# A change to a kernel

A Trainium2 kernel in raw Bass. Each change is traced through the code before it is run; then its result is given, and at the end why.

## The inputs

From the reference program:

~~~python
kernel_name = 'mk_seq_preln_d2_jaxref_r4_515e0a'
~~~

The reference program's inputs, by name, type and shape:

~~~text
L0_attn_x: float32 [4, 1024, 256]
L0_attn_W_in: float32 [256, 1024]
L0_attn_W_A: float32 [512, 16]
L0_attn_W_B: float32 [512, 16]
L0_attn_W_C: float32 [512, 16]
L0_attn_W_out: float32 [512, 256]
L0_attn_norm_w: float32 [512]
L0_ffn_gate_w: float32 [8, 256]
L0_ffn_gate_b: float32 [8]
L0_ffn_w1: float32 [8, 256, 512]
L0_ffn_b1: float32 [8, 512]
L0_ffn_w2: float32 [8, 512, 256]
L0_ffn_b2: float32 [8, 256]
L1_attn_W_qkv: float32 [768, 256]
L1_attn_W_o: float32 [256, 256]
L1_ffn_Wr: float32 [256, 16]
L1_ffn_Wg: float32 [16, 256, 128]
L1_ffn_Wu: float32 [16, 256, 128]
L1_ffn_Wd: float32 [16, 128, 256]
L1_ffn_Sg: float32 [256, 256]
L1_ffn_Su: float32 [256, 256]
L1_ffn_Sd: float32 [256, 256]
~~~

## The kernel

This version passes the check below. Parts that the changes do not touch are left out, as marked.

~~~python
import concourse.bass as bass
from concourse import mybir
from contextlib import ExitStack
FP32 = mybir.dt.float32
FP32R = mybir.dt.float32r
BF16 = mybir.dt.bfloat16
U32 = mybir.dt.uint32
ALU = mybir.AluOpType
ACT = mybir.ActivationFunctionType
AXX = mybir.AxisListType.X
P = 128
H = P // 2
BATCH, SEQ, DM = 4, 1024, 256
TOK = BATCH * SEQ
NT = TOK // P
TPB = SEQ // P
# ... lines 17 to 112 left out
def front(nc, sb, pb, sem, c, x_in, w_in_dram, w_abc_dram, w_out_dram, norm_w_dram, x1_dram, w_gate_dram, gate_b_dram,
          gathered, kept, E, fetch):
    ident, mhalf, one, neg_one, causal4 = c["ident"], c["mhalf"], c["one"], c["neg_one"], c["causal4"]
    B4, C = BATCH, TPB
# ... lines 117 to 164 left out
    r_token = sb("r_token", [P, C, B4, 2])
# ... lines 166 to 237 left out
    def of_chunk(tile, ch):
        return tile[:].rearrange("p (b k) i -> p b k i", k=C)[:, :, ch, :]
    def live(ch):
        return 0 <= ch < C
    with nc.Block(no_gpsimd_drain=True) as block:
        @block.sync
        def _(sp):
# ... lines 245 to 264 left out
            for ch in range(C):
                store(ch)
                if ch + 3 < C:
# ... lines 268 to 275 left out
            for s in range(2):
                sp.wait_ge(x1_stored[s], 16 * (C // 2))
            sp.wait_ge(padded, 32 * E)
        @block.gpsimd
        def _(pool):
# ... lines 281 to 316 left out
            nc.gpsimd.iota(r_token[:], pattern=[[2 * P, C], [2 * SEQ, B4], [1, 2]], base=0, channel_multiplier=2,
# ... lines 318 to 322 left out
            for k in range(C + 3):
# ... lines 324 to 351 left out
            for s in range(2):
                pool.wait_ge(scattered[s], 32 * B4 * (C // 2))
        @block.vector
        def _(dve):
# ... lines 356 to 420 left out
                dve.wait_ge(st_done, q + 1)
                nc.vector.scalar_tensor_tensor(out=state[:], in0=state[:], scalar=decay[:, q % 2:q % 2 + 1],
                                               in1=ps_s[:].rearrange("p b t -> p (b t)"), op0=ALU.mult,
                                               op1=ALU.add).then_inc(state_ready, 1)
            def measure_x1(q, b):
                n = B4 * q + b
                r_norm_chain.at(n)
                dve.wait_ge(x1_ready, n + 1)
                r_norm_chain.link(nc.vector.bn_stats(r_stats[:, b, :], x1[:, q % 2, b, :]))
                r_norm_chain.step(nc.vector.bn_aggr(r_mean_var[:, b, :], r_stats[:, b, :]))
            def spread_x1(r):
                r_norm_chain.wait()
                nc.vector.tensor_scalar(r_var_eps[:], r_mean_var[:, :, 1], LN_EPS, None, ALU.add).then_inc(r_var_ready, 1)
            def normalise_x1(r, b):
                if b == 0:
                    dve.wait_ge(r_rstd_ready, r + 1)
                    wait(dve, scattered[r % 2], 32 * B4 * (r // 2))
                    nc.vector.tensor_copy(r_xn[:, r % 2, :, :, DM], r_token[:, r]).then_inc(r_placed, 1)
                nc.vector.tensor_scalar(r_xn[:, r % 2, b, :, 0:DM], x1[:, r % 2, b, :].unsqueeze(1).broadcast_to([P, 2, DM]), r_mean_var[:, b, 0:1],
                                        r_rstd[:, b:b + 1], ALU.subtract, ALU.mult).then_inc(r_xn_ready, 1)
            def sort(r):
                sort_chain.at(r)
                dve.wait_ge(logits_done, r + 1)
                nc.vector.tensor_tensor(logits[:], ps_logits, gate_b[:].unsqueeze(1).broadcast_to([P, B4, E]),
                                        ALU.add).then_inc(logits_taken, 1)
                dve.wait_ge(logits_taken, r + 1)
                for b in range(B4):
                    sort_chain.step(nc.vector.max(best[:, b, :], logits[:, b, :]))
                sort_chain.wait()
                wait(dve, exp_ready, r)
                nc.vector.tensor_tensor(shifted[:], best[:], best[:, :, 0:1].broadcast_to([P, B4, E]),
                                        ALU.subtract).then_inc(shifted_ready, 1)
            def choose(r):
                top_chain.at(r)
                for b in range(B4):
                    top_chain.step(nc.vector.max_index(best_at[:, b, :], best[:, b, :], logits[:, b, :]))
                top_chain.wait()
                top_chain.link(nc.vector.tensor_copy(best_f[:], best_at[:, :, 0:2]))
                top_chain.link(nc.vector.tensor_tensor(hot[:].rearrange("p b i e -> p (b i) e"),
                                                       experts[:].unsqueeze(1).broadcast_to([P, 2 * B4, E]),
                                                       best_f[:].rearrange("p b i -> p (b i)").unsqueeze(2).broadcast_to([P, 2 * B4, E]),
                                                       ALU.is_equal))
                wait(dve, rank_done, r)
                nc.vector.tensor_tensor(both[:, 0:B4], hot[:, :, 0, :], hot[:, :, 1, :], ALU.add).then_inc(both_ready, 1)
            def weights(r):
                soft_chain.at(r)
                dve.wait_ge(exp_ready, r + 1)
                soft_chain.link(nc.vector.reduce_sum(total[:], expd[:], AXX))
                soft_chain.link(nc.vector.reciprocal(inv[:], total[:]))
                nc.vector.tensor_tensor(of_chunk(prob_all, r), expd[:, :, 0:2], inv[:].unsqueeze(2).broadcast_to([P, B4, 2]),
                                        ALU.mult).then_inc(kept_ready, 1)
            def place(u):
                place_chain.at(u)
                dve.wait_ge(rank_done, u + 1)
                wait(dve, row_ready, 2 * u)
                nc.vector.tensor_tensor(row[:], free_row[:].unsqueeze(1).broadcast_to([P, B4, E]),
                                        ps_rank[:, 0:B4 * E].rearrange("p (b e) -> p b e", e=E), ALU.add).then_inc(row_ready, 1)
                dve.wait_ge(row_ready, 2 * u + 1)
                nc.vector.tensor_tensor(free_row[:], free_row[:], ps_rank[:, B4 * E:(B4 + 1) * E], ALU.add).then_inc(row_ready, 1)
                place_chain.link(nc.vector.tensor_tensor(hot_row[:], hot[:], row[:].unsqueeze(2).broadcast_to([P, B4, 2, E]), ALU.mult))
                place_chain.link(nc.vector.reduce_sum(pos_f[:], hot_row[:], AXX))
                wait(dve, scattered[u % 2], 32 * B4 * (u // 2))
                nc.vector.tensor_copy(pos[:, u % 2], pos_f[:]).then_inc(pos_ready, 1)
            measure_x(0)
            for b in range(B4):
                normalise_x(0, b)
            dve.wait_ge(w_out_loaded, 32)
            for j in range(KI):
                nc.vector.tensor_scalar(w_out[:, j, :], w_out[:, j, :], norm_w[:, j:j + 1], None, ALU.mult).then_inc(w_steps, 1)
            dve.wait_ge(c["ready"], 6)
            dve.wait_ge(zeroed, 8)
            dve.wait_ge(set_up, 11)
            dve.wait_ge(w_gate_loaded, 32)
            for k in range(C + 3):
                q, r, u = k - 1, k - 2, k - 3
                if live(q):
                    operands(q)
                if live(q - 1) and live(q):
                    update_state(q - 1)
                if live(r):
# ... lines 501 to 507 stand in the diff
                if live(q):
                    keep_scores(q)
                if live(r):
                    for b in range(B4):
# ... lines 512 to 518 stand in the diff
                if live(k + 1):
                    measure_x(k + 1)
                if live(q):
                    sum_squares(q, 1)
                if live(k + 1):
                    normalise_x(k + 1, 0)
                if live(q):
                    mean_square(q, 0)
                if live(k + 1):
                    normalise_x(k + 1, 1)
                if live(k):
                    gate(k, 3)
                if live(q):
                    add(q, 0)
# ... lines 533 to 539 stand in the diff
                    sum_squares(q, 2)
# ... lines 541 to 559 stand in the diff
            nc.vector.tensor_copy(pad_row[:], free_row[0:1, :]).then_inc(list_ready, 1)
            chain.link(nc.vector.tensor_tensor(count[:], free_row[:], region[:], ALU.subtract))
            chain.link(nc.vector.tensor_scalar(count_i[:], count[:], float(P - 1), None, ALU.add))
            chain.link(nc.vector.tensor_scalar(count_i[:], count_i[:], P.bit_length() - 1, None, ALU.logical_shift_right))
            chain.link(nc.vector.tensor_copy(n_tiles[:], count_i[:]))
            chain.step(nc.vector.tensor_scalar(room[:], n_tiles[:], -float(P), float(CAP), ALU.mult, ALU.add))
            chain.link(nc.vector.tensor_tensor_scan(end[:], one_e[:], n_tiles[:], 0.0, ALU.mult, ALU.add))
            chain.link(nc.vector.tensor_scalar(passed[:, 0], end[:], place_no[:], None, ALU.is_le))
            chain.link(nc.vector.tensor_tensor(passed[:, 1], passed[:, 0], room[:], ALU.mult))
            chain.link(nc.vector.reduce_sum(sums_of[:], passed[:], AXX))
            nc.vector.tensor_scalar(entry[:, 0:1], sums_of[:, 0:1], float(E - 1), None, ALU.min).then_inc(entry_ready, 1)
            nc.vector.scalar_tensor_tensor(out=entry[:, 1:2], in0=place_no[:], scalar=float(P), in1=sums_of[:, 1:2], op0=ALU.mult,
                                           op1=ALU.add).then_inc(entry_ready, 1)
            dve.wait_ge(list_done, 1)
            nc.vector.tensor_copy(tile_list[:], ps_list[0:1, :, 0:n_list]).then_inc(list_ready, 1)
            dve.wait_ge(kept_ready, C)
            dve.wait_ge(list_ready, 2)
        @block.scalar
        def _(act):
            def copy_x(k, b):
                n = B4 * k + b
                act.wait_ge(tx_done, n + 1)
                wait(act, xz_done, 2 * (n - 1))
                nc.scalar.activation(xnt[:, n % 2], ps_ta[:, 0:KD, :], ACT.Copy).then_inc(xnt_ready, 1)
            def gate_a(k, b):
                n = B4 * k + b
                act.wait_ge(xz_done, 2 * n + 1)
                wait(act, gated_ready, n - 1)
                nc.scalar.activation(sig_a[:, n % 2, :], ps_h[0][:], ACT.Sigmoid).then_inc(sig_ready, 1)
            def gate_z(k, b):
                n = B4 * k + b
                act.wait_ge(xz_done, 2 * n + 2)
                wait(act, xi_ready, n - 1)
                nc.scalar.activation(sig_z[:, n % 2, :], ps_h[1][:], ACT.Sigmoid).then_inc(sig_ready, 1)
            def copy_xi(k, b):
                n = B4 * k + b
                act.wait_ge(xit_done, n + 1)
                wait(act, abc_done, n - 1)
                nc.scalar.activation(xit[:, n % 2], ps_ta[:], ACT.Copy).then_inc(xit_ready, 1)
            def copy_abc(k, b):
                n = B4 * k + b
                act.wait_ge(abc_done, n + 1)
                wait(act, bx_ready, 5 * (k - 1))
                nc.scalar.activation(abc[:, k % 2, b, :], ps_abc, ACT.Copy).then_inc(abc_ready, 1)
            def exp_a(q):
                act.wait_ge(clipped, q + 1)
                wait(act, cum_done, q)
                nc.scalar.activation(ea[:, :, 0:NS], a_clip[:], ACT.Exp).then_inc(ea_ready, 1)
            def soften(u):
                act.wait_ge(shifted_ready, u + 1)
                wait(act, kept_ready, u)
                nc.scalar.activation(expd[:], shifted[:], ACT.Exp).then_inc(exp_ready, 1)
            def exp_sums(q):
                act.wait_ge(cum_done, q + 1)
                wait(act, bx_ready, 5 * q)
                wait(act, state_ready, q - 1)
                nc.scalar.activation(e_inv[:].rearrange("p b n -> p (b n)"), ps_cum[:, 0:S4], ACT.Exp,
                                     scale=-1.0).then_inc(exps_ready, 1)
                nc.scalar.activation(e_all[:].rearrange("p i b n -> p (i b n)"), ps_cum[:, S4:5 * S4],
                                     ACT.Exp).then_inc(exps_ready, 1)
                nc.scalar.activation(decay[:, q % 2:q % 2 + 1], ps_cum[:, 5 * S4:5 * S4 + 1], ACT.Exp).then_inc(exps_ready, 1)
            def copy_bxt(q):
                act.wait_ge(bxt_done, q + 1)
                wait(act, s_done, q)
                nc.scalar.activation(bxt[:], ps_tb[:, 0, :], ACT.Copy).then_inc(bxt_ready, 1)
            def copy_c0(q):
                act.wait_ge(c0_done, q + 1)
                nc.scalar.activation(c0t[:], ps_tb[:], ACT.Copy).then_inc(c0_ready, 1)
            def copy_c1(q):
                act.wait_ge(c1_done, q + 1)
                nc.scalar.activation(c1t[:], ps_tb[:, :, H:P], ACT.Copy).then_inc(c1_ready, 1)
            def copy_cp(q):
                act.wait_ge(cp_done, q + 1)
                wait(act, y_done, B4 * q)
                nc.scalar.activation(cpt[:], ps_tb[:], ACT.Copy).then_inc(cp_ready, 1)
            def take(q, b):
                n = B4 * q + b
                act.wait_ge(y_done, n + 1)
                wait(act, o_done, n - 1)
                nc.scalar.activation(ys[:, n % 2], ps_y[:], ACT.Copy).then_inc(ys_ready, 1)
# ... lines 640 to 647 left out
            for k in range(C + 3):
# ... lines 649 to 707 left out
        def _(pe):
# ... lines 709 to 826 left out
            def weigh(r, half):
                if half == 0:
                    pe.wait_ge(r_xnt_ready, 2 * r + 2)
                    if live(r + 2):
                        pe.wait_ge(abc_ready, B4 * (r + 2) + 2)
                    elif r + 2 == C:
                        pe.wait_ge(exps_ready, 3 * C)
                    else:
                        pe.wait_ge(logits_taken, r)
                elif live(r + 2):
                    pe.wait_ge(abc_ready, B4 * (r + 3))
                else:
                    wait(pe, row_ready, 2 * r)
                for b in range(half * 2, half * 2 + 2):
                    for kd in range(KD):
                        last = nc.tensor.matmul(ps_logits[:, b, :], r_xnt[:, kd, b, :], w_gate[:, kd, :],
                                                start=(kd == 0), stop=(kd == KD - 1))
                if half == 1:
                    last.then_inc(logits_done, 1)
            def rank(u):
                pe.wait_ge(both_ready, u + 1)
                if live(u + 3):
                    pe.wait_ge(abc_ready, B4 * (u + 3) + 2)
                elif u + 3 > C:
                    pe.wait_ge(logits_taken, u + 1)
                tiles = both[:].rearrange("p b e -> p (b e)")
                nc.tensor.matmul(ps_rank, earlier[:], tiles, start=True, stop=False)
                for j in range(1, B4 + 1):
                    last = nc.tensor.matmul(ps_rank[:, j * E:], all_ones[:], tiles[:, 0:(B4 + 1 - j) * E], start=False, stop=(j == B4))
                last.then_inc(rank_done, 1)
            pe.wait_ge(c["ready"], 6)
            turn_x(0, 0)
            pe.wait_ge(w_in_loaded, 16)
            for k in range(C + 3):
                q, r, u = k - 1, k - 2, k - 3
                if live(k):
                    go_in(k, 0, 0)
                if live(q):
                    turn_bx(q)
                if live(k):
                    turn_x(k, 1)
                    go_in(k, 0, 1)
                if live(q):
                    turn_c0(q)
                if live(k):
                    go_in(k, 1, 0)
                if live(q):
                    turn_c1(q)
                if live(k):
                    go_in(k, 1, 1)
                    turn_xi(k, 0)
                if live(q):
                    score(q)
                    turn_cp(q)
                if live(k):
                    turn_x(k, 2)
                    if k == 0:
                        pe.wait_ge(w_abc_loaded, 16)
                    states(k, 0)
                    go_in(k, 2, 0)
                if live(q):
                    if q == 0:
                        pe.wait_ge(w_steps, KI)
                    scan(q, 0)
                if live(k):
                    turn_xi(k, 1)
                    go_in(k, 2, 1)
                    turn_x(k, 3)
                if live(r):
                    turn_x1(r, 0)
                if live(q):
                    scan(q, 1)
                if live(k):
                    states(k, 1)
                if live(q):
                    go_out(q, 0)
                if live(r):
                    turn_x1(r, 1)
                if live(k):
                    go_in(k, 3, 0)
                    turn_xi(k, 2)
# ... lines 908 to 914 stand in the diff
                if live(k):
                    states(k, 2)
                if live(q):
                    go_out(q, 1)
                if live(k):
                    turn_xi(k, 3)
                if live(q):
                    scan(q, 3)
                if live(k):
# ... lines 924 to 931 stand in the diff
                    cumulate(k)
                if live(q):
                    go_out(q, 3)
                if live(q + 1) and live(q):
                    new_state(q)
            pe.wait_ge(entry_ready, 2)
            for i in range(2):
                last = nc.tensor.matmul(ps_list[0:1, i, :], entry[:, i:i + 1], ident[:], start=True, stop=True)
            last.then_inc(list_done, 1)
RING = 6
def run_experts(nc, sb, pb, sem, c, name, E, gathered, outputs, kept, up, down, weights, late, by_row=False):
    ident = c["ident"]
    n_list = 2 * NT + E - 1
    width, w_up, b_up = up
    blocks, w_down, b_down = down
    hidden = blocks * P
    relu = b_up is not None
    tiles = kept["tiles"]
    x_t = sb(name + "x_t", [P, RING, gathered.shape[1]])
    xt = sb(name + "xt", [P, 2, KD, P])
    h = sb(name + "h", [P, 2, hidden])
    ht = sb(name + "ht", [P, 2, blocks, P])
    y = sb(name + "y", [P, RING, DM])
    if by_row:
        place, spare = sb(name + "place", [P, n_list], U32), sb(name + "spare", [P, n_list])
        place_taken, spare_ready = sem(name + "place_taken"), sem(name + "spare_ready")
    if not relu:
        sig = sb(name + "sig", [P, 2, hidden])
        act_g = sb(name + "act_g", [P, 2, hidden])
    ps_x = pb(name + "ps_x", [P, KD, P])
    ps_h = [pb(f"{name}ps_h{s}", [P, width]) for s in range(2)]
    ps_ht = [pb(f"{name}ps_ht{s}", [P, blocks, P]) for s in range(2)]
    ps_y = [pb(f"{name}ps_y{s}", [P, DM]) for s in range(2)]
    x_loaded = [sem(f"{name}x_loaded{s}") for s in range(RING)]
    stored = [sem(f"{name}stored{s}") for s in range(RING)]
    xt_done, xt_ready, h_done, sig_ready, gated, h_ready, ht_done, ht_ready, y_done, y_ready = (sem(name + n) for n in (
        "xt_done", "xt_ready", "h_done", "sig_ready", "gated", "h_ready", "ht_done", "ht_ready", "y_done", "y_ready"))
    def entries(eng, t, what, top):
        n = min(4, n_list - t)
        return nc.values_load_multi_w_load_instructions(
            tiles[0:1, what, t:t + n], engines=[eng.engine], min_val=0, max_val=top,
            skip_runtime_bounds_check_because="every entry of the list is a minimum with this bound, or made from one")[1]
    def live(t):
        return 0 <= t < n_list
    with nc.Block(no_gpsimd_drain=True) as block:
        @block.sync
        def _(sp):
            row = {}
            def load(t):
                if t % 4 == 0:
                    row.update(enumerate(entries(sp, t, 1, E * CAP + (E - 1) * P), t))
                wait(sp, xt_done, t - RING + 1)
                if by_row:
                    wait(sp, place_taken, t - RING + 1)
                sp.dma_start(x_t[:, t % RING, :], gathered[bass.ds(row[t], P), :]).then_inc(x_loaded[t % RING], 16)
            for t in range(n_list):
                load(t)
        if by_row:
            @block.gpsimd
            def _(pool):
                def send(t):
                    pool.wait_ge(place_taken, t + 1)
                    pool.wait_ge(y_ready, t + 1)
                    nc.gpsimd.indirect_dma_start(out=outputs[:, :], out_offset=bass.IndirectOffsetOnAxis(ap=place[:, t:t + 1], axis=0),
                                                 in_=y[:, t % RING, :], in_offset=None).then_inc(stored[t % RING], 16)
                nc.gpsimd.iota(spare[:], pattern=[[P, n_list]], base=2 * TOK, channel_multiplier=1,
                               allow_small_or_imprecise_dtypes=True).then_inc(spare_ready, 1)
                for t in range(n_list):
                    send(t)
                for s in range(RING):
                    pool.wait_ge(stored[s], 16 * len(range(s, n_list, RING)))
        @block.tensor
        def _(pe):
            expert = {}
            def look_up(t):
                expert.update(enumerate(entries(pe, t, 0, E - 1), t))
            def turn_x(t):
                pe.wait_ge(x_loaded[t % RING], 16 * (t // RING) + 16)
                wait(pe, xt_ready, t)
                for j in range(KD):
# ... lines 1012 to 1034 left out
            pe.wait_ge(*weights)
# ... lines 1036 to 1047 left out
        def _(dve):
# ... lines 1049 to 1068 left out
            def take_place(t):
                dve.wait_ge(x_loaded[t % RING], 16 * (t // RING) + 16)
                nc.vector.tensor_tensor(place[:, t:t + 1], x_t[:, t % RING, DM:DM + 1], spare[:, t:t + 1], ALU.min).then_inc(place_taken, 1)
            dve.wait_ge(*weights)
# ... lines 1073 to 1113 left out
def run_wide_experts(nc, sb, pb, sem, c, E, gathered, outputs, kept, w1_dram, b1_turned, w_down, b_down, weights):
# ... lines 1115 to 1126 left out
    place, spare = sb("m0_place", [P, n_list], U32), sb("m0_spare", [P, n_list])
# ... lines 1128 to 1141 left out
    def live(t):
        return 0 <= t < n_list
    with nc.Block(no_gpsimd_drain=True) as block:
# ... lines 1145 to 1162 left out
        def _(pool):
            def send(t):
                pool.wait_ge(place_taken, t + 1)
                pool.wait_ge(y_ready, t + 1)
                nc.gpsimd.indirect_dma_start(out=outputs[:, :], out_offset=bass.IndirectOffsetOnAxis(ap=place[:, t:t + 1], axis=0),
# ... lines 1168 to 1175 left out
        def _(pe):
# ... lines 1177 to 1202 left out
            pe.wait_ge(*weights)
# ... lines 1204 to 1213 left out
        def _(dve):
# ... lines 1215 to 1226 left out
            def take_place(t):
                dve.wait_ge(x_loaded[t % RING], 16 * (t // RING) + 16)
                nc.vector.tensor_tensor(place[:, t:t + 1], x_t[:, t % RING, DM:DM + 1], spare[:, t:t + 1], ALU.min).then_inc(place_taken, 1)
            dve.wait_ge(*weights)
# ... lines 1231 to 1297 left out
    def live(g):
        return 0 <= g < groups
# ... lines 1300 to 1509 left out
def attention(nc, sb, pb, sem, c, q_first, k_first, first_loaded, qkt_dram, vs, total, heads_dram, inv_dram):
# ... lines 1511 to 1545 left out
    chunks, place, diagonals = [], {}, []
    for n, together in enumerate(order):
        pieces, col = [], 0
        for kc, h in together:
            q0, width = region[kc, h]
            pieces.append((kc, q0, col, width))
            place[kc, h] = (n, n * STC + col, q0)
# ... lines 1553 to 1595 left out
    def live(p):
        return 0 <= p < pairs
    with nc.Block(no_gpsimd_drain=True) as block:
# ... lines 1599 to 1709 left out
        def _(pe):
# ... lines 1711 to 1741 left out
            def average(p, r):
# ... lines 1743 to 1745 left out
                pe.wait_ge(exp_ready, NX * p + max(NST * head + place[kc, q0 // STC][0] + 1 for head, kc, q0, *_ in steps))
# ... lines 1747 to 1749 left out
                for g, (head, kc, q0, width, col) in enumerate(steps):
                    _, at, first = place[kc, q0 // STC]
# ... lines 1752 to 1784 left out
def back(nc, sb, pb, sem, c, E, heads_dram, inv_dram, res_dram, gathered, w_o_dram, w_gate_dram, total, xnt,
# ... lines 1786 to 1855 left out
    def live(g):
        return 0 <= g < NG
# ... lines 1858 to 1863 left out
    with nc.Block(no_gpsimd_drain=True) as block:
# ... lines 1865 to 1940 left out
        def _(dve):
# ... lines 1942 to 1972 left out
            def choose(g):
                tiles = range(g * G, (g + 1) * G)
                these = slice(g * G, (g + 1) * G)
                dve.wait_ge(logits_done, g + 1)
                nc.vector.tensor_copy(logits[:, these, :], ps_logits[g % 2]).then_inc(logits_taken, 1)
                top_chain.at(g)
                dve.wait_ge(logits_taken, g + 1)
                for t in tiles:
                    top_chain.step(nc.vector.max(best[:, t, :], logits[:, t, :]))
                top_chain.wait()
                for j, t in enumerate(tiles):
                    top_chain.step(nc.vector.max_index(best_at[:, j, :], best[:, t, :], logits[:, t, :]))
                top_chain.wait()
                top_chain.link(nc.vector.tensor_copy(best_all[:, these, :], best_at[:, :, 0:2]))
                top_chain.link(nc.vector.tensor_tensor(hot[:].rearrange("p j i e -> p (j i) e"),
                                                       experts[:].unsqueeze(1).broadcast_to([P, 2 * G, E]),
                                                       best_all[:, these, :].rearrange("p j i -> p (j i)").unsqueeze(2).broadcast_to([P, 2 * G, E]),
                                                       ALU.is_equal))
                wait(dve, rank_done, g)
                nc.vector.tensor_tensor(both[:, 0:G], hot[:, :, 0, :], hot[:, :, 1, :], ALU.add).then_inc(both_ready, 1)
# ... lines 1993 to 2004 left out
            def place(g):
                place_chain.at(g)
                dve.wait_ge(rank_done, g + 1)
                wait(dve, row_ready, 2 * g)
                nc.vector.tensor_tensor(row[:], free_row[:].unsqueeze(1).broadcast_to([P, G, E]),
                                        ps_rank[:, 0:G * E].rearrange("p (j e) -> p j e", e=E), ALU.add).then_inc(row_ready, 1)
                dve.wait_ge(row_ready, 2 * g + 1)
                nc.vector.tensor_tensor(free_row[:], free_row[:], ps_rank[:, G * E:(G + 1) * E], ALU.add).then_inc(row_ready, 1)
                place_chain.link(nc.vector.tensor_tensor(hot_row[:], hot[:], row[:].unsqueeze(2).broadcast_to([P, G, 2, E]), ALU.mult))
                place_chain.link(nc.vector.reduce_sum(pos_f_all[:, g * G:(g + 1) * G, :], hot_row[:], AXX))
                nc.vector.tensor_copy(pos[:, g * G:(g + 1) * G, :], pos_f_all[:, g * G:(g + 1) * G, :]).then_inc(pos_ready, 1)
# ... lines 2016 to 2018 left out
            for tick in range(NG + 3):
# ... lines 2020 to 2024 left out
                if live(tick - 3):
                    place(tick - 3)
                if adding(tick) is not None:
                    add_shared(adding(tick))
                if live(tick - 2):
                    choose(tick - 2)
# ... lines 2031 to 2092 left out
        def _(pe):
# ... lines 2094 to 2108 left out
            def weigh(g):
                pe.wait_ge(xt_ready, g + 1)
                wait(pe, logits_taken, g - 1)
                for j in range(G):
                    for kd in range(KD):
                        last = nc.tensor.matmul(ps_logits[g % 2][:, j, :], xnt[:, kd, (g * G + j) * P:(g * G + j + 1) * P], w_gate[:, kd, :],
                                                start=(kd == 0), stop=(kd == KD - 1))
                last.then_inc(logits_done, 1)
            def rank(g):
                pe.wait_ge(both_ready, g + 1)
                tiles = both[:].rearrange("p j e -> p (j e)")
                nc.tensor.matmul(ps_rank, earlier[:], tiles, start=True, stop=False)
                for j in range(1, G + 1):
                    last = nc.tensor.matmul(ps_rank[:, j * E:], all_ones[:], tiles[:, 0:(G + 1 - j) * E], start=False, stop=(j == G))
                last.then_inc(rank_done, 1)
# ... lines 2124 to 2145 left out
            for tick in range(NG + 3):
# ... lines 2147 to 2150 left out
                if live(tick - 3):
                    rank(tick - 3)
                if going_up(tick) is not None:
                    go_up(going_up(tick))
                if live(tick - 1):
                    if tick == 1:
                        pe.wait_ge(w_loaded, 16)
                    weigh(tick - 1)
# ... lines 2159 to 2164 left out
def finish(nc, sb, pb, sem, c, outputs, kept, total, xnt, weights, out_dram):
    w_up, w_down, w_loaded = weights
# ... lines 2167 to 2186 left out
    def live(k):
        return 0 <= k < NS
# ... lines 2189 to 2281 left out
def build(nc, x, w_in, w_abc, w_out, norm_w, gate_w, gate_b, w1, b1, w2, b2, w_qkv, w_o, rope, w_route, w_gu, w_d,
# ... lines 2283 to 2310 left out
    with ExitStack() as whole:
# ... lines 2312 to 2316 left out
        with ExitStack() as first:
# ... lines 2318 to 2322 left out
            with ExitStack() as weights:
                wsb = lambda n, s, d=FP32: weights.enter_context(nc.sbuf_tensor(n, s, d))
# ... lines 2325 to 2373 left out
def load_shared(eng, weights, sg, su, sd):
    w_up, w_down, loaded = weights
# ... lines 2376 to 2418 left out
~~~

## The check

Each version is built for the chip and then run in the instruction-level simulator with its race detector on. The run must end, and the outputs must be finite and agree with the reference within bounds. A version can fail by a data race, a semaphore race, a deadlock, NaN or inf, wrong values, a read of memory that it has not written, or a refusal by the build. The simulator fills memory that was never written with NaN and refuses most reads of bytes that still belong to an earlier tile.

## Change 1, to the kernel above

~~~diff
--- before.py
+++ after.py
@@ -501,7 +501,7 @@
                     spread_x1(r)
                 if live(k):
                     gate(k, 0)
-                if live(u):
+                if live(u) and u < C - 2:
                     choose(u)
                 if live(k):
                     gate(k, 1)
@@ -512,7 +512,7 @@
                         normalise_x1(r, b)
                 if live(k):
                     gate(k, 2)
-                if live(u):
+                if live(u) and u < C - 2:
                     weights(u)
                 if live(q):
                     sum_squares(q, 0)
@@ -533,7 +533,7 @@
                 if live(k + 1):
                     normalise_x(k + 1, 2)
                     normalise_x(k + 1, 3)
-                if live(u):
+                if live(u) and u < C - 2:
                     place(u)
                 if live(q):
                     measure_x1(q, 0)
@@ -541,19 +541,27 @@
                     mean_square(q, 1)
                     add(q, 1)
                     measure_x1(q, 1)
+                if k >= C and live(r):
+                    sort(r)
+                    choose(r)
                 if live(k):
                     clip(k)
                 if live(q):
                     sum_squares(q, 3)
                     mean_square(q, 2)
-                if live(r):
+                if live(r) and k < C:
                     sort(r)
                 if live(q):
                     add(q, 2)
                     mean_square(q, 3)
                     measure_x1(q, 2)
+                if k >= C and live(r):
+                    place(r)
+                if live(q):
                     add(q, 3)
                     measure_x1(q, 3)
+                if k >= C and live(r):
+                    weights(r)
             chain = Chain(dve, list_steps, 9)
             chain.at(0)
             dve.wait_ge(row_ready, 2 * C)
@@ -908,7 +916,9 @@
                     go_in(k, 3, 1)
                 if live(r):
                     weigh(r, 0)
-                if live(u):
+                if live(r) and k >= C:
+                    weigh(r, 1)
+                if live(u) and u < C - 2:
                     rank(u)
                 if live(q):
                     scan(q, 2)
@@ -924,8 +934,10 @@
                     states(k, 3)
                 if live(q):
                     go_out(q, 2)
-                if live(r):
+                if live(r) and k < C:
                     weigh(r, 1)
+                if live(r) and k >= C:
+                    rank(r)
                 if live(k + 1):
                     turn_x(k + 1, 0)
                 if live(k):
~~~

### Trace

1. Hunks in diff order, with `C = TPB = 1024 // 128 = 8`, `q = k-1`, `r = k-2`, `u = k-3`, and k running 0 to 10.
   - Vector, three hunks: `choose(u)`, `weights(u)` and `place(u)` now run only for `u < C - 2 = 6`. They touch `best_at`, `hot`, `both`, `prob_all`, `row`, `free_row` and `pos`, and the semaphores both_ready, kept_ready, row_ready and pos_ready.
   - Vector, fourth hunk: for `k >= C`, `sort(r); choose(r)` run after `measure_x1(q, 1)`. The old `sort(r)` is kept for `k < C`. `place(r)` comes after `measure_x1(q, 2)`, and `weights(r)` ends the trip. `add(q, 3)` and `measure_x1(q, 3)` get their own `if live(q)`.
   - Tensor, fifth hunk: for `k >= C`, `weigh(r, 1)` follows `weigh(r, 0)` directly. `rank(u)` is limited to `u < 6`.
   - Tensor, sixth hunk: the old `weigh(r, 1)` is kept for `k < C`, and `rank(r)` is added for `k >= C`. The banks are those of `ps_logits` and `ps_rank`.

2. Coverage of the routing steps.
   Trips k = 3 to 8 run u = 0 to 5. Trip k = 8 also runs r = 6, and k = 9 runs r = 7. At k = 10, r = 8 is not live, and u = 7 fails `u < 6`.
   Each of choose, weights and place therefore runs exactly once for 0 to 7, and sort and both halves of weigh likewise. rank runs for 0 to 5 through u and for 6 and 7 through r.
   The final `dve.wait_ge(row_ready, 2 * C)` wants 16, and eight places give 16. The totals agree.

3. Early trips.
   For k = 0 to 7 every new `k >= C` branch is off, and `u < 6` holds since u is at most 4. The order on both queues is the old one. In the fourth hunk the split `if live(q):` leaves `add(q, 3)` after `measure_x1(q, 2)`, with nothing emitted between them. These trips carry no new ordering.

4. Trip k = 8 on the tensor queue: q = 7, r = 6, u = 5.
   `live(k)` is false, so the go_in, turn_xi and states calls drop out. In the printed order the fifth hunk gives `weigh(6, 0)`, `weigh(6, 1)`, `rank(5)`, then `scan(7, 2)`.
   Before the change the order was `weigh(6, 0)`, `rank(5)`, `scan(7, 2)`, ..., `go_out(7, 2)`, `weigh(6, 1)`. `weigh(6, 1)` has thus moved ahead of `rank(5)`. The waits that travel with it are the question.

5. Waits of `weigh(6, 0)`.
   It waits `r_xnt_ready` for 14. Then `live(r + 2)` is `live(8)`, false, and `r + 2 == C` holds, so it waits `exps_ready` for 24. That needs `exp_sums(7)` on the scalar engine, which needs cum_done 8, and `cumulate(7)` is issued at k = 7, one trip earlier. The placing of the scalar call is in lines left out. This wait belonged to the same point before the change.

6. Waits of `weigh(6, 1)`.
   With half = 1 the branch is `elif live(r + 2)`, which is `live(8)`, false, so the `else` runs: `wait(pe, row_ready, 2 * r)`, asking for 12.
   Could 12 be met without place(5)? The increments of `row_ready` printed are the two in `place(u)`, each `.then_inc(row_ready, 1)`. `place(u)` itself does `wait(dve, row_ready, 2 * u)` and then `dve.wait_ge(row_ready, 2 * u + 1)`, so the count starts at 0 and each place adds exactly 2. After places 0 to 4 the value is 10. Reaching 12 requires both increments of `place(5)`.
   The body of the helper `wait` is not printed. Its use beside the `2 * u + 1` wait fits a plain "at least n" wait.

7. What `place(5)` needs.
   Its first line after the chain mark is `dve.wait_ge(rank_done, u + 1)`, asking for 6. `rank_done` is raised once per rank by `last.then_inc(rank_done, 1)`. Ranks 0 to 4 ran at k = 3 to 7, so the value is 5. The sixth increment is `rank(5)`.
   `rank(5)` stands after `weigh(6, 1)` on the tensor queue, as step 4 shows.

8. Could the tensor engine reach `rank(5)` past the waiting `weigh(6, 1)`?
   The Trainium skill's page on TensorE allows only LDWEIGHTS to be pulled ahead of matmuls already in flight; MATMULs stay in program order. The wait on `row_ready` is an explicit `pe` wait in the engine's own instruction stream, so the later matmuls of `rank(5)`, and their increment, stay behind it.

9. Could the vector queue supply 12 some other way?
   At k = 8 its relevant order is `choose(5)` (both_ready 6), `weights(5)`, `place(5)`, `measure_x1(7, 0)`, and later `sort(6)`, `choose(6)`, `place(6)`. `place(6)` is the only other place in this trip; it stands after `place(5)` on the same stream, and it waits `rank_done` 7 anyway. No other engine increments `row_ready` in the printed code.
   The cycle is closed: the tensor engine at `weigh(6, 1)` waits for row_ready 12, the vector engine at `place(5)` waits for rank_done 6, and that increment is behind the tensor engine's wait.

10. Remaining places, briefly.
   At k = 9 the order would be `weigh(7, 0)`, `weigh(7, 1)`, `rank(7)`, with `u = 6` excluded. `weigh(7, 1)` wants row_ready 14, which is places 0 to 6, and `rank(6)` is issued at k = 8, so that trip has no such inversion.
   `rank(6)` has u + 3 = 9 > 8 and waits `logits_taken` for 7. `sort(6)` supplies the seventh and precedes `choose(6)`, so that wait is consistent.
   `choose(6)` overwrites `hot` after `place(5)` has been issued, but execution never gets that far. No new operand kind or memory is introduced, so the operands give the build no new reason to refuse.

11. Weighing.
   The cycle at k = 8 does not depend on timing: with row_ready at 10 and rank_done at 5, neither side can advance on any schedule. Any race among the later moved accesses would lie beyond it. The forecast is a deadlock between `weigh(6, 1)` and `place(5)`, with every engine that depends on them stalled behind.

Verdict before the run: it deadlocks (chance of passing: 3 in 100).

### Result

The version deadlocked.

~~~text
DeadlockException: Deadlock detected!
simulate(): machine quiescent with 42 timeline(s) still parked — deadlock:
  core 0 I-102: parked on SemWait { wait: SyncWait { sync_type: semaphore, id: 165, ant_name: Some("p_x1_ready"), wait_mode: sem_ge_imm, wait_value: Some(32), wait_reg: None }, receive_overhead_ns: 0 }
  core 0 I-1634: parked on SemWait { wait: SyncWait { sync_type: semaphore, id: 182, ant_name: Some("p_rank_done"), wait_mode: sem_ge_imm, wait_value: Some(6), wait_reg: None }, receive_overhead_ns: 11 }
  core 0 I-2638: parked on SemWait { wait: SyncWait { sync_type: semaphore, id: 158, ant_name: Some("p_y_done"), wait_mode: sem_ge_imm, wait_value: Some(31), wait_reg: None }, receive_overhead_ns: 4 }
  core 0 I-4408: parked on SemWait { wait: SyncWait { sync_type: semaphore, id: 183, ant_name: Some("p_row_ready"), wait_mode: sem_ge_imm, wait_value: Some(12), wait_reg: None }, receive_overhead_ns: 29 }
[cut]
~~~

## Trying a fix

Step 9 found this cycle: I-4408, parked on p_row_ready 12, is `weigh(6, 1)`; I-1634, parked on p_rank_done 6, is `place(5)`. The repair must issue `rank(5)` before that tensor wait, while the early second half of `weigh` stays in its new position before `scan`.

~~~diff
--- before.py
+++ after.py
@@ -917,8 +917,8 @@
                 if live(r):
                     weigh(r, 0)
+                if live(u) and u < C - 2:
+                    rank(u)
                 if live(r) and k >= C:
                     weigh(r, 1)
-                if live(u) and u < C - 2:
-                    rank(u)
                 if live(q):
                     scan(q, 2)
~~~

The vector queue had already reached `place(5)`, so `rank(5)` lets it raise row_ready to 12 and release `weigh(6, 1)`. `rank(6)` then follows the logits_taken 7 wait. The new risk is a hidden fault: `weights(6)` now ends trip 8 and waits exp_ready 7, and the scalar call of `soften(6)` is left out. If it stands behind work of trip 9 that needs the vector engine, another deadlock shows. It likely stands early, so passing is favoured. Chance of passing: 75 in 100.

The patched version passed the check.

The run confirms that issuing `rank(u)` before the moved `weigh(r, 1)` cures the cycle, and that the vector and scalar work later in the changed trips ends too; it was not run on a chip. No wait was added. The patch gives up only the place of `weigh(6, 1)` ahead of `rank(5)`; it stays ahead of `scan(7, 2)`, which now follows its wait for `place(5)`. The forecast's early place for `soften(6)` was a guess at left-out lines; no other printed place needs mending.

## Why change 1 failed

The rule comes from the code: a wait must not precede, on its own queue, an instruction without which the awaited count cannot be reached. Before the change the tensor queue kept it: `rank(u)` stood ahead of `scan(q, 2)`, and `weigh(r, 1)` came after `go_out(q, 2)`.

A chip would hang too: the cycle lies in the program's own semaphore waits, and the Trainium skill's page on debugging hangs lists an unsatisfiable set of waits as a cause. Not run on a chip.

The trace in hindsight. The forecast of a deadlock was right. Step 6 decided it, and steps 7 to 9 closed the cycle; these steps hold.

Step 6 inferred the unprinted body of the helper `wait` from its use; the message bears it out with `sem_ge_imm`. Step 5 left the place of the scalar call open; the tensor engine got past `weigh(6, 0)` to the `row_ready` wait, so `exps_ready` 24 was met. Step 10's reading that trip k = 9 has no such inversion agrees with the patched version, which keeps that order and passes.

To carry over. When a change moves a step earlier on one engine's queue, evaluate its wait with real loop numbers at the boundary trips, and follow the awaited increment back through the other engines to see whether it depends on an instruction now issued behind the wait.
